# A change to a kernel

A Trainium2 kernel in raw Bass. Each change is traced through the code before it is run; then its result is given, and at the end why.

## The inputs

From the reference program:

~~~python
kernel_name = 'mk_vit_tower_postln_d2_tok_img768_r4_b79022'
~~~

The reference program's inputs, by name, type and shape:

~~~text
x: float32 [32, 3, 96, 96]
L0_tok_W: float32 [768, 192]
L0_tok_b: float32 [192]
L0_tok_positions: float32 [1, 192, 14, 14]
L0_tok_cls_embedding: float32 [1, 1, 192]
L0_attn_qkv_w: float32 [576, 192]
L0_attn_qkv_b: float32 [576]
L0_attn_ln_g: float32 [192]
L0_attn_ln_b: float32 [192]
L0_ffn_ln1_w: float32 [192]
L0_ffn_ln2_w: float32 [192]
L0_ffn_c_attn_w: float32 [576, 192]
L0_ffn_c_proj_w: float32 [192, 192]
L0_ffn_w_g: float32 [8, 192]
L0_ffn_c_fc: float32 [8, 192, 768]
L0_ffn_c_proj_e: float32 [8, 768, 192]
L1_attn_scale: float32 [12]
L1_attn_w_qkv: float32 [576, 192]
L1_attn_w_proj: float32 [192, 192]
L1_attn_b_proj: float32 [192]
L1_ffn_attn_q: float32 [4, 192, 768]
L1_ffn_attn_k: float32 [4, 192, 768]
L1_ffn_attn_v: float32 [4, 192, 768]
L1_ffn_attn_o: float32 [4, 768, 192]
L1_ffn_ffn_wi: float32 [4, 192, 768]
L1_ffn_ffn_wo: float32 [4, 768, 192]
L1_ffn_ln1: float32 [4, 192]
L1_ffn_ln2: float32 [4, 192]
L1_ffn_ln_f: float32 [192]
L1_ffn_rel_emb: float32 [32, 12]
L1_ffn_gate_w: float32 [2, 192, 8]
L1_ffn_moe_w1: float32 [2, 8, 192, 768]
L1_ffn_moe_w2: float32 [2, 8, 768, 192]
~~~

## The kernel

This version passes the check below. Parts that the changes do not touch are left out, as marked.

~~~python
from contextlib import ExitStack
import numpy as np
import concourse.bass as bass
from concourse import mybir
ALU = mybir.AluOpType
ACT = mybir.ActivationFunctionType
AX = mybir.AxisListType
F32 = mybir.dt.float32
F32R = mybir.dt.float32r
BF16 = mybir.dt.bfloat16
I32 = mybir.dt.int32
U32 = mybir.dt.uint32
# ... lines 13 to 15 left out
C = 192
KC = C // 2
H = 12
IPG = 3
TG = IPG * NTOK
G = -(-B // IPG)
T = G * TG
T_REAL = B * NTOK
PD = CIN * PATCH * PATCH
PCH = PD // 128
F = 768
FC = F // 128
E = 8
TOP_K = 2
CAP = TOP_K * T_REAL // E
CAP += CAP % 2
LAYERS = 4
MOE_LAYERS = (1, 3)
NEG = -1.0e30
LN_EPS, RMS_EPS = 1e-5, 1e-6
SMALL_D = C // H
T5_D = 64
BLOCKS = [(0, 3), (3, 3), (6, 3), (9, 2)]
NB = len(BLOCKS)
BLOCK_OF = [b for b, (g0, n) in enumerate(BLOCKS) for _ in range(n)]
TP = TG + TG % 2
CX = 2 * 128
RSQRT_SEED = 1597463007.0
NEIGH, CAUSAL, DIAG, T5 = 0, 1, 2, 3
NATT = 3 + LAYERS
# ... lines 46 to 48 left out
        self.t5 = a >= T5
# ... lines 50 to 53 left out
        self.items = self.chunks // 3
        self.proj = a != NEIGH
        self.pe_mask = not self.t5
        self.och = 128 if self.t5 else KC
        self.ochunks = H * self.d // self.och
# ... lines 59 to 64 left out
ATTS = [Att(a) for a in range(NATT)]
def stages():
    out = [("att", 0), ("att", 1), ("ffn", 0), ("att", 2)]
    for l in range(LAYERS):
        out += [("att", T5 + l), ("ffn", 1 + l)]
    return out
def ffn_runs(f):
    if f == 0:
        return list(range(E))
    return [-1] + (list(range(E)) if f - 1 in MOE_LAYERS else [])
def is_moe(f):
    return f == 0 or f - 1 in MOE_LAYERS
RUN0 = {0: 0}
for _f in range(LAYERS):
# ... lines 79 to 208 stand in the diff
FW_RING = 2
PATCH_RING = 2
K_IDENT, K_BAND, K_BLOCK, K_CAUSAL, K_DIAG, K_BEFORE, K_ONES, K_IOTA = [TG * i for i in range(8)]
K_WIDTH = 7 * TG + G * E
R_LNG, R_LNB, R_BPROJ, R_LNF, R_POS, R_TOKB = range(6)
# ... lines 214 to 219 left out
QK_SMALL = 4 * 32 * 3
# ... lines 221 to 224 left out
def tower(nc, patches, tok_w, consts, rows, gains, gains_ffn, gates_w, head_scale, bias_src, edge,
          aw_neigh, aw_causal, aw_diag, aw_t5, wo_t5, w1_all, w2_all, out):
    with ExitStack() as ctx:
# ... lines 228 to 234 left out
        held = sb("held", [TG, G, C])
        xn = sb("xn", [TG, G, CX])
        xt = sb("xt", [KC + 1, 2, 2, TG])
        xa_hi = sb("xa_hi", [128, G, TP], F32R)
        xa_lo = sb("xa_lo", [128, G, TP], F32R)
        xb = sb("xb", [128, G, TP], F32R)
# ... lines 241 to 244 left out
        row = sb("row", [TG, 6, C])
        gain = sb("gain", [KC, 2, NGAIN])
        gainf = sb("gainf", [128, 2, 1 + LAYERS])
# ... lines 248 to 257 left out
        w1_in = sb("w1_in", [128, 2, F])
        w2_in = sb("w2_in", [128, FC * C])
        w1_hi = sb("w1_hi", [128, FW_RING, 2, F], F32R)
        w1_lo = sb("w1_lo", [128, FW_RING, 2, F], F32R)
        w2_hi = sb("w2_hi", [128, FW_RING, FC, C], F32R)
        w2_lo = sb("w2_lo", [128, FW_RING, FC, C], F32R)
# ... lines 264 to 271 left out
        wide = sb("wide", [TG, NORM_RING, C])
        logit = sb("logit", [TG, G, E])
        best = sb("best", [TG, G, 8])
        best_at = sb("best_at", [TG, G, 8], U32)
        atf = sb("atf", [TG, G, 2])
        gap = sb("gap", [TG, G])
        egap = sb("egap", [TG, G])
        p1 = sb("p1", [TG, G])
        p2 = sb("p2", [TG, G])
        hot1 = sb("hot1", [TG, G, E])
        hot2 = sb("hot2", [TG, G, E])
        both = sb("both", [TG, G, E])
        cnt = sb("cnt", [TG, 2, G, E])
        cw = sb("cw", [TG, G, E])
# ... lines 286 to 296 left out
        hid_hi = sb("hid_hi", [128, 2, FC, 3 * TP], F32R)
        hid_lo = sb("hid_lo", [128, 2, FC, 3 * TP], F32R)
        hid = sb("hid", [128, 2, 3 * TP])
        ps_turn = ps("ps_turn", [128, 512])
        ps_proj = ps("ps_proj", [128, 2, 512])
        ps_score = ps("ps_score", [128, 2, 512])
        ps_pt = ps("ps_pt", [128, 512])
# ... lines 304 to 306 left out
        aw_in = [sem(f"aw_in{i}") for i in range(2)]
        fw_in = sem("fw_in")
        fw_hi = sem("fw_hi")
        fw_ready = sem("fw_ready")
        xhi_ready = sem("xhi_ready")
        hid_ready = sem("hid_ready")
        setup_done = sem("setup_done")
        aw_scaled = sem("aw_scaled")
        stats_ready = sem("stats_ready")
        norm_done = sem("norm_done")
        pool_step = sem("pool_step")
        turn_full = sem("turn_full")
        xt_ready = sem("xt_ready")
        proj_full = sem("proj_full")
        proj_taken = [sem(f"proj_taken{i}") for i in range(2)]
        score_full = sem("score_full")
        score_taken = [sem(f"score_taken{i}") for i in range(2)]
        shifted = sem("shifted")
        prob_ready = sem("prob_ready")
        pt_full = sem("pt_full")
        pt_taken = sem("pt_taken")
        o_full = sem("o_full")
        o_ready = sem("o_ready")
        gap_ready = sem("gap_ready")
        egap_ready = sem("egap_ready")
        hot_ready = sem("hot_ready")
# ... lines 333 to 339 left out
        iota = const[:, K_IOTA:K_IOTA + G * E].rearrange("p (g e) -> p g e", g=G)
# ... lines 341 to 343 left out
        aw_uses = {NEIGH: 16, DIAG: 32, CAUSAL: 16} | {T5 + l: 16 + 32 * (l + 1) for l in range(LAYERS)}
        def v_of(a):
            return v64 if ATTS[a].t5 else v16
        def unit(a, g, u):
            return (a * G + g) * 4 + u
# ... lines 349 to 353 left out
        def _(sp):
            for dst, src in ((const[:], consts), (tokw[:], tok_w), (row[:], rows), (gain[:], gains), (gainf[:], gains_ffn),
# ... lines 356 to 358 left out
                sp.dma_start(dst, src).then_inc(const_in, 16)
            def load_patch(g):
                if g >= PATCH_RING:
                    sp.wait_ge(proj_full, PROJ[(("att", 0), "TOK", g - PATCH_RING)] + 1)
                sp.dma_start(patch[:, g % PATCH_RING, :, :], patches[g]).then_inc(patch_in[g % PATCH_RING], 16)
            def load_aw(a):
                before = {DIAG: NEIGH, T5: CAUSAL}.get(a, a - 1)
                if a > CAUSAL:
                    sp.wait_ge(proj_full, last_item(PROJ, ("att", before)) + 1)
                    if a == DIAG:
                        sp.wait_ge(o_full, (NEIGH + 1) * G)
                src = (aw_neigh, aw_causal, aw_diag)[a] if a < T5 else aw_t5[a - T5]
                dst = aw_small if a in (NEIGH, DIAG) else aw_big
                sp.dma_start(dst[0:src.shape[0], 0:src.shape[1]], src).then_inc(aw_in[a % 2 if a < T5 else 1], 16)
                if a >= T5:
                    sp.dma_start(wo[:], wo_t5[a - T5]).then_inc(aw_in[1], 16)
            def load_fw(r):
                if r >= 1:
                    sp.wait_ge(fw_ready, r)
                sp.dma_start(w1_in[:].rearrange("p c n -> p (c n)"), w1_all[r]).then_inc(fw_in, 16)
                sp.dma_start(w2_in[:], w2_all[r]).then_inc(fw_in, 16)
            load_patch(0)
            load_patch(1)
            load_aw(0)
            for g in range(PATCH_RING, G):
                load_patch(g)
# ... lines 385 to 392 stand in the diff
                    after = {NEIGH: DIAG, CAUSAL: T5, DIAG: None}.get(a, a + 1)
                    if after is not None and after < NATT:
                        load_aw(after)
            for g in range(G):
                n = min(TG, T_REAL - g * TG)
                sp.wait_ge(norm_done, READY[(None, g)] + 1)
                sp.dma_start(out[g * TG:g * TG + n, :], xn[0:n, g, 0:C]).then_inc(out_done, 16)
            sp.wait_ge(out_done, 16 * G)
        @block.tensor
        def _(pe):
            def proj_bank(key):
                n = PROJ[key]
                if n >= 2:
                    pe.wait_ge(proj_taken[n % 2], n // 2)
                return ps_proj[:, n % 2, :]
            def proj_out(key):
                n = PROJ[key]
                pe.wait_ge(proj_taken[n % 2], n // 2 + 1)
# ... lines 411 to 415 left out
            def turn(st, g):
# ... lines 417 to 420 left out
                src = x if st == ("att", DIAG) else xn
# ... lines 422 to 433 left out
            def att_step(st, step):
# ... lines 435 to 441 left out
                elif kind == "TOK":
                    bank = proj_bank(key)
                    pe.wait_ge(patch_in[g % PATCH_RING], 16 * (g // PATCH_RING + 1))
                    for c in range(PCH):
                        last = pe.matmul(bank[0:TG, 0:C], patch[:, g % PATCH_RING, c, :], tokw[:, c, :],
                                         start=(c == 0), stop=(c == PCH - 1))
                    last.then_inc(proj_full, 1)
# ... lines 449 to 454 stand in the diff
                    if a == NEIGH:
                        parts = [(aw_part(a, (2 * which + i) * 2 * width, width), i) for i in range(2)]
                    else:
                        parts = [(aw_part(a, which * 2 * width, width), 0)]
                    for i in range(3):
                        m = 3 * j + i
                        terms = []
                        for w, banded in parts:
                            for c in range(2):
                                k = KC + 1 if a == NEIGH and c == 0 else KC
                                src = xband[0:k, par, c, :] if banded else xt[0:k, par, c, :]
# ... lines 466 to 470 left out
                elif kind == "V":
# ... lines 472 to 474 left out
                    at = (4 if s.t5 or a != NEIGH else 8) * (F if s.t5 else QK_SMALL)
# ... lines 476 to 541 left out
            def ffn_step(st, step):
# ... lines 543 to 563 left out
                elif kind == "U":
                    _, k, b, m = step
                    r = RUN0[f] + k
                    slot = r % FW_RING
# ... lines 568 to 570 left out
                    g0, n = BLOCKS[b]
                    if m == 0 and k == 0:
                        pe.wait_ge(xt_ready, TURNED[(st, "A", g0 + n - 1)] + 1)
# ... lines 574 to 579 left out
                elif kind == "D":
                    _, k, g = step
                    r = RUN0[f] + k
                    slot = r % FW_RING
                    bank = score_bank(key)
                    b = BLOCK_OF[g]
                    if g == BLOCKS[b][0]:
                        pe.wait_ge(hid_ready, HIDDEN[(st, "U", k, b, FC - 1)] + 1)
                    at = (g - BLOCKS[b][0]) * TP
                    for m in range(FC):
                        for i, (src, w) in enumerate(((hid_hi, w2_hi), (hid_hi, w2_lo), (hid_lo, w2_hi))):
                            last = pe.matmul(bank[0:TG, 0:C], src[:, b % 2, m, at:at + TG], w[:, slot, m, :],
                                             start=(m == 0 and i == 0), stop=(m == FC - 1 and i == 2))
# ... lines 593 to 606 stand in the diff
                n = PROJ[key]
                act.wait_ge(proj_full, n + 1)
                return ps_proj[:, n % 2, :], proj_taken[n % 2]
            def turned(st, g):
                n = TURNED[(st, "A", g)]
                act.wait_ge(turn_full, n + 1)
                if st[0] == "ffn":
                    f = st[1]
                    act.activation(xa_hi[:, g, 0:TG], ps_turn[:, 0:TG], ACT.Copy, scale=gainf[:, 0, f:f + 1])
                    act.activation(xb[:, g, 0:TG], ps_turn[:, TP:TP + TG], ACT.Copy,
                                   scale=gainf[:, 1, f:f + 1]).then_inc(xhi_ready, 1)
# ... lines 618 to 622 left out
                else:
                    last = act.activation(xt[0:KC, g % 2, :, :],
                                          ps_turn[0:KC, 0:2 * TG].rearrange("p (c n) -> p c n", c=2), ACT.Copy)
                    if st == ("att", NEIGH):
                        last = act.activation(xband[0:KC, g % 2, :, :],
                                              ps_turn[0:KC, 2 * TG:4 * TG].rearrange("p (c n) -> p c n", c=2), ACT.Copy)
                last.then_inc(xt_ready, 1)
# ... lines 630 to 689 stand in the diff
            def link(ins):
                steps[0] += 1
                ins.then_inc(pool_step, 1)
                pool.wait_ge(pool_step, steps[0])
# ... lines 694 to 738 left out
        def _(dve):
            steps = [0]
            def link(ins):
                steps[0] += 1
                ins.then_inc(dve_step, 1)
                dve.wait_ge(dve_step, steps[0])
            def tell(ins, which, value):
                ins.then_inc(which, 1)
                dve.wait_ge(which, value)
            def start_norm(key, src, rms, eps):
                n = NORMS[key]
                m = n % NORM_RING
                if rms is None:
                    rms = False
                link(dve.bn_stats(stat[:], src))
                link(dve.bn_aggr(mv[:, m, :], stat[:]))
                v, r = var[:, m:m + 1], rs[:, m:m + 1]
                if rms:
                    link(dve.scalar_tensor_tensor(out=mv[:, m, 1:2], in0=mv[:, m, 0:1], scalar=mv[:, m, 0:1],
                                                  in1=mv[:, m, 1:2], op0=ALU.mult, op1=ALU.add))
                link(dve.tensor_scalar(v, mv[:, m, 1:2], eps, None, ALU.add))
                tell(dve.tensor_scalar(r.bitcast(I32), v.bitcast(I32), -0.5, RSQRT_SEED, ALU.mult, ALU.add),
                     stats_ready, n + 1)
            def norm_slot(key):
                n = NORMS[key]
                if n >= NORM_RING:
                    dve.wait_ge(norm_done, n - NORM_RING + 1)
                return n % NORM_RING
            def take_proj(key):
                n = PROJ[key]
                dve.wait_ge(proj_full, n + 1)
                return ps_proj[:, n % 2, :], proj_taken[n % 2], n // 2 + 1
            def take_score(key):
                n = SCORE[key]
                dve.wait_ge(score_full, n + 1)
                return ps_score[:, n % 2, :], score_taken[n % 2], n // 2 + 1
            def softmax_shift(st, step, t5_units):
                a, (_, g, u) = st[1], step
                bank, taken, value = take_score((st, *step))
                scores = bank[0:TG, 0:3 * TG].rearrange("p (h k) -> p h k", h=3)
                dst = prob[:, unit(a, g, u) % 3, :, :]
                if ATTS[a].t5:
                    tell(dve.tensor_tensor(dst, scores, relbias[:, 3 * u:3 * u + 3, :], ALU.add), taken, value)
                    scores = dst
                link(dve.tensor_reduce(negmax[:], scores, AX.X, ALU.max, negate=True))
                ins = dve.tensor_tensor(dst, scores, negmax[:].unsqueeze(2).to_broadcast([TG, 3, TG]), ALU.add)
                if ATTS[a].t5:
                    tell(ins, shifted, unit(a - T5, g, u) + 1)
                else:
                    tell(ins, taken, value)
            def divide(a, g):
# ... lines 790 to 794 left out
                for b in range(2):
                    ins = dve.tensor_tensor(
# ... lines 797 to 822 left out
            def scale_weights(a):
                dve.wait_ge(aw_in[a % 2], aw_uses[a])
                n = 2 * QK_SMALL
                if a == NEIGH:
                    s = float(SMALL_D) ** -0.5
                    link(dve.tensor_scalar(aw_small[:, 0:n], aw_small[:, 0:n], 1.2 * s, None, ALU.mult))
                    ins = dve.tensor_scalar(aw_small[:, n:2 * n], aw_small[:, n:2 * n], -0.2 * s, None, ALU.mult)
                elif a == CAUSAL:
                    ins = dve.tensor_scalar(aw_big[:, 0:n], aw_big[:, 0:n], float(SMALL_D) ** -0.5, None, ALU.mult)
                else:
                    w = aw_part(DIAG, 0, QK_SMALL)[0:KC]
# ... lines 834 to 972 stand in the diff
    z = np.zeros((G * IPG, NTOK, PD), np.float32)
    p = x.reshape(B, CIN, GRID, PATCH, GRID, PATCH).transpose(0, 2, 4, 1, 3, 5).reshape(B, GRID * GRID, PD)
    z[:B, 1:] = p
    patches = z.reshape(G, TG, PCH, 128).transpose(0, 3, 2, 1)
# ... lines 977 to 1013 left out
    hs = np.broadcast_to(np.repeat(f["L1_attn_scale"], 32)[None], (KC, QK_SMALL))
# ... lines 1015 to 1072 left out
~~~

## The check

Each version is built for the chip and then run in the instruction-level simulator with its race detector on. The run must end, and the outputs must be finite and agree with the reference within bounds. A version can fail by a data race, a semaphore race, a deadlock, NaN or inf, wrong values, a read of memory that it has not written, or a refusal by the build. The simulator fills memory that was never written with NaN and refuses most reads of bytes that still belong to an earlier tile.

## Change 1, to the kernel above

~~~diff
--- before.py
+++ after.py
@@ -79,130 +79,137 @@
     RUN0[_f + 1] = RUN0[_f] + len(ffn_runs(_f))
 NRUNS = RUN0[LAYERS] + len(ffn_runs(LAYERS))
 FFN_AFTER = {CAUSAL: 0} | {T5 + l: 1 + l for l in range(LAYERS)}
-def att_order(a):
+def qkv(a, g):
+    return [(kind, g, j) for kind in ("Q", "K", "V") for j in range(ATTS[a].items)]
+def att_order(a, last_stage, follower):
     s = ATTS[a]
-    def qkv(g):
-        return [[("Q", g, j)] for j in range(s.items)] + [[("K", g, j)] for j in range(s.items)] + \
-               [[("V", g, j)] for j in range(s.items)]
+    ffn_next = follower[0] == "ffn"
     out = []
-    if a == 0:
-        out += [("TOK", 0), ("TOK", 1)]
-    out.append(("A", 0))
-    for x in qkv(0):
-        out += x
-    if a == 0:
-        out.append(("TOK", 2))
-    out.append(("A", 1))
+    if a == NEIGH:
+        out += [("SC", NEIGH), ("TOK", 0), ("TOK", 1), ("A", 0)] + qkv(a, 0) + [("TOK", 2), ("A", 1)]
+    elif last_stage[0] == "ffn":
+        out += qkv(a, 0)
     units = 4 * G
+    fill, given = [], 0
     for n in range(units + 3):
         g, u = divmod(n, 4)
         if u == 0:
             fill = []
             if s.proj and 2 <= g:
-                fill += [[("OT", g - 2, j)] for j in range(s.items)]
-            if a == 0 and g + 3 < G:
-                fill.append([("TOK", g + 3)])
-            more = qkv(g + 1) if g + 1 < G else []
+                fill += [("OT", g - 2, j) for j in range(s.items)]
+            if a == NEIGH and g + 3 < G:
+                fill.append(("TOK", g + 3))
+            more = qkv(a, g + 1) if g + 1 < G else []
             fill += more[:len(more) // 2]
             if s.proj and 2 <= g:
-                fill.append([("Y", g - 2)])
+                fill.append(("Y", g - 2))
             fill += more[len(more) // 2:]
             if a in (NEIGH, DIAG) and g >= 3:
-                fill.append([("N2", g - 3)])
+                fill.append(("N2", g - 3))
             if g + 2 < G:
-                fill.append([("A", g + 2)])
+                fill.append(("A", g + 2))
+            if ffn_next and 3 <= g < G:
+                fill.append(("next", ("A", g - 3)))
+                if follower[1] == 0 and g >= 4:
+                    fill.append(("next", ("L", g - 4)))
+            if not ffn_next and g == G - 1:
+                fill += [("next", ("A", 0)), ("next", ("A", 1))]
+            if not ffn_next and g == G:
+                fill += [("next", x) for x in qkv(follower[1], 0)]
             count, given, gap = len(fill), 0, 0
+        if n == 8 and a == NEIGH:
+            out.append(("SC", CAUSAL))
+        if n == 1 and a in FFN_AFTER:
+            out.append(("W", RUN0[FFN_AFTER[a]]))
         steps = []
         if n < units:
-            steps.append([("S", g, u)])
-        if n == 1 and a in FFN_AFTER:
-            out.append(("W", RUN0[FFN_AFTER[a]]))
+            steps.append(("S", g, u))
         if 1 <= n <= units:
-            steps.append([("E", (n - 1) // 4, (n - 1) % 4)])
+            steps.append(("E", (n - 1) // 4, (n - 1) % 4))
         if 2 <= n < units + 2:
-            steps.append([("PT", (n - 2) // 4, (n - 2) % 4)])
+            steps.append(("PT", (n - 2) // 4, (n - 2) % 4))
         if 3 <= n:
-            steps.append([("PV", (n - 3) // 4, (n - 3) % 4)])
-        gaps = 4 * len(steps)
+            steps.append(("PV", (n - 3) // 4, (n - 3) % 4))
         for x in steps:
-            out += x
-            if x[0][0] == "E":
+            out.append(x)
+            if x[0] == "E":
                 continue
             gap += 1
-            upto = -(-count * gap // 12)
-            for y in fill[given:upto]:
-                out += y
-            given = max(given, min(upto, count))
+            upto = min(-(-count * gap // 12), count)
+            out += fill[given:upto]
+            given = max(given, upto)
         if u == 3:
-            for y in fill[given:]:
-                out += y
+            out += fill[given:]
             given = count
-    for y in fill[given:]:
-        out += y
-    last = [G - 2, G - 1] if s.proj else []
-    if s.proj and ("Y", G - 2) in out:
-        last = [G - 1]
-    for g in last:
-        out += [("OT", g, j) for j in range(s.items)] + [("Y", g)]
+    out += fill[given:]
+    if s.proj:
+        out += [("OT", G - 1, j) for j in range(s.items)] + [("Y", G - 1)]
     if a in (NEIGH, DIAG):
         out += [("N2", g) for g in range(G) if ("N2", g) not in out]
     return out
-def ffn_order(f):
+def ffn_order(f, last):
     out = []
     runs = ffn_runs(f)
     before = []
+    turns = [("A", g) for g in range(G - 3, G)]
+    gates = [("L", g) for g in range(G - 4 if f == 0 else 0, G)] if is_moe(f) else []
     for k in range(len(runs)):
         for b, (g0, n) in enumerate(BLOCKS):
-            if k == 0:
-                for g in range(g0, g0 + n):
-                    out.append(("A", g))
-                    if f == 0:
-                        out.append(("L", g))
-            if f == 0 and (k, b) == (0, 1):
-                out += [("U", k, b, m) for m in range(FC)]
-                for g in range(g0 + n, G):
-                    out += [("A", g), ("L", g)]
-                out += [("CNT",), ("GATE",)] + before
-                before = []
-            else:
-                for m in range(FC):
-                    out.append(("U", k, b, m))
-                    if m and before:
-                        out.append(before.pop(0))
-                    if m == 0 and b == 1 and k + 1 < len(runs):
-                        out.append(("W", RUN0[f] + k + 1))
-            if f == 0 and (k, b) == (0, 1):
-                out.append(("W", RUN0[f] + 1))
+            for m in range(FC):
+                out.append(("U", k, b, m))
+                if turns and m != 1:
+                    out.append(turns.pop(0))
+                if gates and (b > 0 or m > 1):
+                    out.append(gates.pop(0))
+                if m % 2 and before and not (f == 0 and (k, b) == (0, 1)):
+                    out.append(before.pop(0))
+                if f == 0 and (k, b) == (0, 1):
+                    out += {0: [("CNT",)], 1: [("SC", DIAG)], 2: [("GATE",)], 4: before}.get(m, [])
+                    if m == 4:
+                        before = []
+                if m == 0 and b == 1 and k + 1 < len(runs) and not (f == 0 and k == 0):
+                    out.append(("W", RUN0[f] + k + 1))
+                if (f, k, b, m) == (0, 0, 1, 3):
+                    out.append(("W", RUN0[f] + 1))
+                if not last and k == len(runs) - 1 and b == NB - 1 and m in (2, 4):
+                    out.append(("next", ("A", m // 2 - 1)))
             out += before
             before = [("D", k, g) for g in range(g0, g0 + n)]
             if f and is_moe(f) and (k, b) == (0, NB - 1):
-                out += [("L", g) for g in range(G)] + [("GATE",)]
+                out += [("GATE",)]
     out += before
-    if f == LAYERS:
+    if last:
         out += [("N2", g) for g in range(G)]
-    seen = set()
-    return [x for x in out if x not in seen and not seen.add(x)]
-def order(stage):
-    return att_order(stage[1]) if stage[0] == "att" else ffn_order(stage[1])
+    return out
+def program():
+    every = stages()
+    out = []
+    for i, st in enumerate(every):
+        follower = every[i + 1] if i + 1 < len(every) else None
+        steps = att_order(st[1], every[i - 1], follower) if st[0] == "att" else ffn_order(st[1], follower is None)
+        for x in steps:
+            out.append((follower, x[1]) if x[0] == "next" else (st, x))
+    return out
+PROGRAM = program()
 def numbered():
     proj, score, turned, ready, norms, hidden = {}, {}, {}, {}, {}, {}
     every = stages()
-    for st, after in zip(every, every[1:] + [None]):
-        for step in order(st):
-            key = (st, *step)
-            if step[0] in ("TOK", "Q", "K", "V", "OT", "Y", "U"):
-                proj[key] = len(proj)
-                if step[0] == "U":
-                    hidden[key] = len(hidden)
-            elif step[0] in ("S", "L", "CNT", "D"):
-                score[key] = len(score)
-            elif step[0] == "A":
-                turned[key] = len(turned)
-            if step[0] in ("TOK", "Y", "N2") or (st == ("att", NEIGH) and step[0] == "PV" and step[2] == 3) \
-                    or (step[0] == "D" and step[1] == len(ffn_runs(st[1])) - 1):
-                g = step[2] if step[0] == "D" else step[1]
-                norms[(st, step[0], g)] = len(norms)
-                ready[(st if step[0] == "TOK" else after, g)] = len(norms) - 1
+    after = dict(zip(every, every[1:] + [None]))
+    for st, step in PROGRAM:
+        key = (st, *step)
+        if step[0] in ("TOK", "Q", "K", "V", "OT", "Y", "U"):
+            proj[key] = len(proj)
+            if step[0] == "U":
+                hidden[key] = len(hidden)
+        elif step[0] in ("S", "L", "CNT", "D"):
+            score[key] = len(score)
+        elif step[0] == "A":
+            turned[key] = len(turned)
+        if step[0] in ("TOK", "Y", "N2") or (st == ("att", NEIGH) and step[0] == "PV" and step[2] == 3) \
+                or (step[0] == "D" and step[1] == len(ffn_runs(st[1])) - 1):
+            g = step[2] if step[0] == "D" else step[1]
+            norms[(st, step[0], g)] = len(norms)
+            ready[(st if step[0] == "TOK" else after[st], g)] = len(norms) - 1
     return proj, score, turned, ready, norms, hidden
 PROJ, SCORE, TURNED, READY, NORMS, HIDDEN = numbered()
 NORM_RING = 6
@@ -385,8 +392,8 @@
             load_aw(1)
             load_fw(0)
             for st in stages():
-                for step in order(st):
-                    if step[0] == "W" and step[1] + 1 < NRUNS:
+                for at, step in PROGRAM:
+                    if at == st and step[0] == "W" and step[1] + 1 < NRUNS:
                         load_fw(step[1] + 1)
                 if st[0] == "att":
                     a = st[1]
@@ -449,6 +456,10 @@
                 elif kind in ("Q", "K"):
                     j = step[2]
                     bank = proj_bank(key)
+                    if step == ("Q", 0, 0):
+                        pe.wait_ge(aw_in[a % 2 if a < T5 else 1], aw_uses[a])
+                        if a < T5:
+                            pe.wait_ge(aw_scaled, a + 1)
                     pe.wait_ge(xt_ready, TURNED[(st, "A", g)] + 1)
                     width = F if s.t5 else QK_SMALL
                     which = 0 if kind == "Q" else 1
@@ -593,14 +604,8 @@
                     last.then_inc(score_full, 1)
             pe.wait_ge(const_in, 16 * NCONST)
             pe.wait_ge(setup_done, 1)
-            for st in stages():
-                if st[0] == "att":
-                    a = st[1]
-                    pe.wait_ge(aw_in[a % 2 if a < T5 else 1], aw_uses[a])
-                    if a < T5:
-                        pe.wait_ge(aw_scaled, a + 1)
-                for step in order(st):
-                    (att_step if st[0] == "att" else ffn_step)(st, step)
+            for st, step in PROGRAM:
+                (att_step if st[0] == "att" else ffn_step)(st, step)
         @block.scalar
         def _(act):
             def take_proj(key):
@@ -630,60 +635,59 @@
             act.wait_ge(const_in, 16 * NCONST)
             act.wait_ge(setup_done, 1)
             gates = 0
-            for st in stages():
-                for step in order(st):
-                    kind = step[0]
-                    key = (st, *step)
-                    if kind == "A":
-                        turned(st, step[1])
-                    elif kind in ("Q", "K"):
-                        bank, taken = take_proj(key)
-                        j = step[2]
-                        dst = qt if kind == "Q" else kt
-                        act.activation(dst[:, step[1] % 2, 3 * j:3 * j + 3, :],
-                                       bank[:, 0:3 * TG].rearrange("p (c n) -> p c n", c=3), ACT.Copy).then_inc(taken, 1)
-                    elif kind == "E":
-                        _, g, u = step
-                        a = st[1]
-                        n = SCORE[(st, "S", g, u)]
-                        if ATTS[a].t5:
-                            act.wait_ge(shifted, unit(a - T5, g, u) + 1)
-                        else:
-                            act.wait_ge(score_taken[n % 2], n // 2 + 1)
-                        act.activation(prob[:, unit(a, g, u) % 3, :, :], prob[:, unit(a, g, u) % 3, :, :], ACT.Exp).then_inc(prob_ready, 1)
-                    elif kind == "PT":
-                        _, g, u = step
-                        act.wait_ge(pt_full, unit(st[1], g, u) + 1)
-                        act.activation(probt[:, u % 2, :, :], ps_pt[0:TG, 0:3 * TG].rearrange("p (c n) -> p c n", c=3),
-                                       ACT.Copy).then_inc(pt_taken, 1)
-                    elif kind == "OT":
-                        bank, taken = take_proj(key)
-                        _, g, j = step
-                        s = ATTS[st[1]]
-                        n = s.ochunks // s.items
-                        act.activation(ot[0:s.och, j * n:(j + 1) * n, :],
-                                       bank[0:s.och, 0:n * TG].rearrange("p (c n) -> p c n", c=n),
-                                       ACT.Copy).then_inc(taken, 1)
-                    elif kind == "GATE":
-                        gates += 1
-                        act.wait_ge(gap_ready, gates)
-                        act.activation(egap[:], gap[:], ACT.Exp).then_inc(egap_ready, 1)
-                    elif kind == "U":
-                        bank, taken = take_proj(key)
-                        _, k, b, m = step
-                        n = BLOCKS[b][1] * TP
-                        h = HIDDEN[key]
-                        func = ACT.Relu if ffn_runs(st[1])[k] < 0 else ACT.Gelu
-                        if h >= 2:
-                            act.wait_ge(hid_ready, h - 1)
-                        act.activation(hid[:, h % 2, 0:n], bank[:, 0:n], func)
-                        act.activation(hid_hi[:, b % 2, m, 0:n], bank[:, 0:n], func).then_inc(taken, 1)
-                    elif kind == "W":
-                        r = step[1]
-                        act.wait_ge(fw_in, 32 * (r + 1))
-                        act.activation(w1_hi[:, r % FW_RING, :, :], w1_in[:], ACT.Copy)
-                        act.activation(w2_hi[:, r % FW_RING, :, :].rearrange("p m c -> p (m c)"), w2_in[:],
-                                       ACT.Copy).then_inc(fw_hi, 1)
+            for st, step in PROGRAM:
+                kind = step[0]
+                key = (st, *step)
+                if kind == "A":
+                    turned(st, step[1])
+                elif kind in ("Q", "K"):
+                    bank, taken = take_proj(key)
+                    j = step[2]
+                    dst = qt if kind == "Q" else kt
+                    act.activation(dst[:, step[1] % 2, 3 * j:3 * j + 3, :],
+                                   bank[:, 0:3 * TG].rearrange("p (c n) -> p c n", c=3), ACT.Copy).then_inc(taken, 1)
+                elif kind == "E":
+                    _, g, u = step
+                    a = st[1]
+                    n = SCORE[(st, "S", g, u)]
+                    if ATTS[a].t5:
+                        act.wait_ge(shifted, unit(a - T5, g, u) + 1)
+                    else:
+                        act.wait_ge(score_taken[n % 2], n // 2 + 1)
+                    act.activation(prob[:, unit(a, g, u) % 3, :, :], prob[:, unit(a, g, u) % 3, :, :], ACT.Exp).then_inc(prob_ready, 1)
+                elif kind == "PT":
+                    _, g, u = step
+                    act.wait_ge(pt_full, unit(st[1], g, u) + 1)
+                    act.activation(probt[:, u % 2, :, :], ps_pt[0:TG, 0:3 * TG].rearrange("p (c n) -> p c n", c=3),
+                                   ACT.Copy).then_inc(pt_taken, 1)
+                elif kind == "OT":
+                    bank, taken = take_proj(key)
+                    _, g, j = step
+                    s = ATTS[st[1]]
+                    n = s.ochunks // s.items
+                    act.activation(ot[0:s.och, j * n:(j + 1) * n, :],
+                                   bank[0:s.och, 0:n * TG].rearrange("p (c n) -> p c n", c=n),
+                                   ACT.Copy).then_inc(taken, 1)
+                elif kind == "GATE":
+                    gates += 1
+                    act.wait_ge(gap_ready, gates)
+                    act.activation(egap[:], gap[:], ACT.Exp).then_inc(egap_ready, 1)
+                elif kind == "U":
+                    bank, taken = take_proj(key)
+                    _, k, b, m = step
+                    n = BLOCKS[b][1] * TP
+                    h = HIDDEN[key]
+                    func = ACT.Relu if ffn_runs(st[1])[k] < 0 else ACT.Gelu
+                    if h >= 2:
+                        act.wait_ge(hid_ready, h - 1)
+                    act.activation(hid[:, h % 2, 0:n], bank[:, 0:n], func)
+                    act.activation(hid_hi[:, b % 2, m, 0:n], bank[:, 0:n], func).then_inc(taken, 1)
+                elif kind == "W":
+                    r = step[1]
+                    act.wait_ge(fw_in, 32 * (r + 1))
+                    act.activation(w1_hi[:, r % FW_RING, :, :], w1_in[:], ACT.Copy)
+                    act.activation(w2_hi[:, r % FW_RING, :, :].rearrange("p m c -> p (m c)"), w2_in[:],
+                                   ACT.Copy).then_inc(fw_hi, 1)
         @block.gpsimd
         def _(pool):
             steps = [0]
@@ -834,139 +838,138 @@
                     ins = dve.tensor_tensor(w, w, hscale[:].unsqueeze(1).to_broadcast([KC, 2, QK_SMALL]), ALU.mult)
                 tell(ins, aw_scaled, a + 1)
             gates = 0
-            for st in stages():
-                if st[0] == "att" and st[1] < T5:
-                    scale_weights(st[1])
-                for step in order(st):
-                    kind = step[0]
-                    key = (st, *step)
-                    if kind == "TOK":
-                        g = step[1]
-                        bank, taken, value = take_proj(key)
-                        tell(dve.tensor_tensor(x[:, g, :], bank[0:TG, 0:C], row[:, R_POS, :], ALU.add), taken, value)
-                        norm_slot((st, "TOK", g))
-                        start_norm((st, "TOK", g), x[:, g, :], False, LN_EPS)
-                    elif kind == "A" and st[0] == "ffn":
-                        g, f = step[1], st[1]
-                        n = TURNED[key]
-                        dve.wait_ge(xhi_ready, sum(1 for k, v in TURNED.items() if k[0][0] == "ffn" and v <= n))
+            for st, step in PROGRAM:
+                kind = step[0]
+                key = (st, *step)
+                if kind == "SC":
+                    scale_weights(step[1])
+                elif kind == "TOK":
+                    g = step[1]
+                    bank, taken, value = take_proj(key)
+                    tell(dve.tensor_tensor(x[:, g, :], bank[0:TG, 0:C], row[:, R_POS, :], ALU.add), taken, value)
+                    norm_slot((st, "TOK", g))
+                    start_norm((st, "TOK", g), x[:, g, :], False, LN_EPS)
+                elif kind == "A" and st[0] == "ffn":
+                    g, f = step[1], st[1]
+                    n = TURNED[key]
+                    dve.wait_ge(xhi_ready, sum(1 for k, v in TURNED.items() if k[0][0] == "ffn" and v <= n))
+                    link(dve.scalar_tensor_tensor(
+                        out=xa_lo[:, g, 0:TG], in0=ps_turn[:, 0:TG], scalar=gainf[:, 0, f:f + 1],
+                        in1=xa_hi[:, g, 0:TG].bitcast(F32), op0=ALU.mult, op1=ALU.subtract))
+                    tell(dve.scalar_tensor_tensor(
+                        out=xb[64:128, g, 0:TG], in0=ps_turn[64:128, TP:TP + TG], scalar=gainf[64:128, 1, f:f + 1],
+                        in1=xb[64:128, g, 0:TG].bitcast(F32), op0=ALU.mult, op1=ALU.subtract), xt_ready, n + 1)
+                elif kind == "W":
+                    r = step[1]
+                    dve.wait_ge(fw_hi, r + 1)
+                    slot = r % FW_RING
+                    link(dve.tensor_tensor(w1_lo[:, slot, 0, :], w1_in[:, 0, :],
+                                           w1_hi[:, slot, 0, :].bitcast(F32), ALU.subtract))
+                    link(dve.tensor_tensor(w1_lo[0:64, slot, 1, :], w1_in[0:64, 1, :],
+                                           w1_hi[0:64, slot, 1, :].bitcast(F32), ALU.subtract))
+                    tell(dve.tensor_tensor(w2_lo[:, slot, :, :].rearrange("p m c -> p (m c)"), w2_in[:],
+                                           w2_hi[:, slot, :, :].rearrange("p m c -> p (m c)").bitcast(F32),
+                                           ALU.subtract), fw_ready, r + 1)
+                elif kind == "U":
+                    _, k, b, m = step
+                    n, h = BLOCKS[b][1] * TP, HIDDEN[key]
+                    dve.wait_ge(proj_taken[PROJ[key] % 2], PROJ[key] // 2 + 1)
+                    tell(dve.tensor_tensor(hid_lo[:, b % 2, m, 0:n], hid[:, h % 2, 0:n],
+                                           hid_hi[:, b % 2, m, 0:n].bitcast(F32), ALU.subtract), hid_ready, h + 1)
+                elif kind == "V":
+                    _, g, j = step
+                    bank, taken, value = take_proj(key)
+                    s = ATTS[st[1]]
+                    hs = H // s.items
+                    if s.t5:
+                        link(dve.memset(v64[:, (st[1] * G + g) % 3, j * hs:(j + 1) * hs, s.d:s.d + 1], 1.0))
+                    tell(dve.tensor_copy(v_of(st[1])[:, (st[1] * G + g) % 3, j * hs:(j + 1) * hs, 0:s.d],
+                                         bank[0:TG, 0:hs * s.d].rearrange("p (h d) -> p h d", h=hs)), taken, value)
+                elif kind == "S":
+                    softmax_shift(st, step, 0)
+                elif kind == "PV" and step[2] == 3:
+                    g = step[1]
+                    divide(st[1], g)
+                    if st[1] == NEIGH:
+                        m = norm_slot((st, "PV", g))
+                        link(dve.tensor_tensor(wide[:, m, :], o[:, g % 2, 0:C], x[:, g, :], ALU.add))
+                        start_norm((st, "PV", g), wide[:, m, :], False, LN_EPS)
+                elif kind == "Y":
+                    g, a = step[1], st[1]
+                    bank, taken, value = take_proj(key)
+                    y = bank[0:TG, 0:C]
+                    m = norm_slot((st, "Y", g))
+                    if a == DIAG:
+                        tell(dve.scalar_tensor_tensor(out=wide[:, m, :], in0=x[:, g, :], scalar=2.0, in1=y,
+                                                      op0=ALU.mult, op1=ALU.add), taken, value)
+                        link(dve.tensor_tensor(wide[:, m, :], wide[:, m, :], row[:, R_BPROJ, :], ALU.add))
+                        start_norm((st, "Y", g), wide[:, m, :], False, LN_EPS)
+                    else:
+                        tell(dve.tensor_tensor(x[:, g, :], y, x[:, g, :], ALU.add), taken, value)
+                        start_norm((st, "Y", g), x[:, g, :], a >= T5, RMS_EPS if a >= T5 else LN_EPS)
+                elif kind == "N2":
+                    g = step[1]
+                    before = "PV" if st == ("att", NEIGH) else "Y" if st[0] == "att" else "D"
+                    dve.wait_ge(norm_done, NORMS[(st, before, g)] + 1)
+                    norm_slot((st, "N2", g))
+                    rms = st == ("att", DIAG)
+                    src = held[:, g, :] if st[0] == "ffn" else x[:, g, :]
+                    start_norm((st, "N2", g), src, rms, RMS_EPS if rms else LN_EPS)
+                elif kind == "L":
+                    g = step[1]
+                    bank, taken, value = take_score(key)
+                    tell(dve.tensor_copy(logit[:, g, :], bank[0:TG, 0:E]), taken, value)
+                    link(dve.max(best[:, g, :], logit[:, g, :]))
+                    link(dve.max_index(best_at[:, g, :], best[:, g, :], logit[:, g, :]))
+                    if g == G - 1:
+                        link(dve.tensor_copy(atf[:], best_at[:, :, 0:2]))
+                        for k, hot in enumerate((hot1, hot2)):
+                            link(dve.tensor_tensor(hot[:], iota, atf[:, :, k:k + 1].to_broadcast([TG, G, E]),
+                                                   ALU.is_equal))
+                        if st[1] == 0:
+                            tell(dve.tensor_tensor(both[:], hot1[:], hot2[:], ALU.add), hot_ready, 1)
+                elif kind == "CNT":
+                    bank, taken, value = take_score(key)
+                    tell(dve.tensor_copy(cnt[:].rearrange("p a g e -> p (a g e)"), bank[0:TG, 0:2 * G * E]),
+                         taken, value)
+                    for g in range(1, G - 1):
+                        link(dve.tensor_tensor(cnt[:, 1, g, :], cnt[:, 1, g, :], cnt[:, 1, g - 1, :], ALU.add))
+                    link(dve.tensor_tensor(cnt[:, 0, 1:G, :], cnt[:, 0, 1:G, :], cnt[:, 1, 0:G - 1, :], ALU.add))
+                elif kind == "GATE":
+                    gates += 1
+                    tell(dve.tensor_tensor(gap[:], best[:, :, 1], best[:, :, 0], ALU.subtract), gap_ready, gates)
+                    dve.wait_ge(egap_ready, gates)
+                    link(dve.tensor_scalar(p1[:], egap[:], 1.0, None, ALU.add))
+                    link(dve.reciprocal(p1[:], p1[:]))
+                    link(dve.tensor_tensor(p2[:], p1[:], egap[:], ALU.mult))
+                    link(dve.tensor_tensor(hot1[:], hot1[:], p1[:].unsqueeze(2).to_broadcast([TG, G, E]), ALU.mult))
+                    link(dve.tensor_tensor(hot2[:], hot2[:], p2[:].unsqueeze(2).to_broadcast([TG, G, E]), ALU.mult))
+                    link(dve.tensor_tensor(cw[:], hot1[:], hot2[:], ALU.add))
+                    if st[1] == 0:
                         link(dve.scalar_tensor_tensor(
-                            out=xa_lo[:, g, 0:TG], in0=ps_turn[:, 0:TG], scalar=gainf[:, 0, f:f + 1],
-                            in1=xa_hi[:, g, 0:TG].bitcast(F32), op0=ALU.mult, op1=ALU.subtract))
-                        tell(dve.scalar_tensor_tensor(
-                            out=xb[64:128, g, 0:TG], in0=ps_turn[64:128, TP:TP + TG], scalar=gainf[64:128, 1, f:f + 1],
-                            in1=xb[64:128, g, 0:TG].bitcast(F32), op0=ALU.mult, op1=ALU.subtract), xt_ready, n + 1)
-                    elif kind == "W":
-                        r = step[1]
-                        dve.wait_ge(fw_hi, r + 1)
-                        slot = r % FW_RING
-                        link(dve.tensor_tensor(w1_lo[:, slot, 0, :], w1_in[:, 0, :],
-                                               w1_hi[:, slot, 0, :].bitcast(F32), ALU.subtract))
-                        link(dve.tensor_tensor(w1_lo[0:64, slot, 1, :], w1_in[0:64, 1, :],
-                                               w1_hi[0:64, slot, 1, :].bitcast(F32), ALU.subtract))
-                        tell(dve.tensor_tensor(w2_lo[:, slot, :, :].rearrange("p m c -> p (m c)"), w2_in[:],
-                                               w2_hi[:, slot, :, :].rearrange("p m c -> p (m c)").bitcast(F32),
-                                               ALU.subtract), fw_ready, r + 1)
-                    elif kind == "U":
-                        _, k, b, m = step
-                        n, h = BLOCKS[b][1] * TP, HIDDEN[key]
-                        dve.wait_ge(proj_taken[PROJ[key] % 2], PROJ[key] // 2 + 1)
-                        tell(dve.tensor_tensor(hid_lo[:, b % 2, m, 0:n], hid[:, h % 2, 0:n],
-                                               hid_hi[:, b % 2, m, 0:n].bitcast(F32), ALU.subtract), hid_ready, h + 1)
-                    elif kind == "V":
-                        _, g, j = step
-                        bank, taken, value = take_proj(key)
-                        s = ATTS[st[1]]
-                        hs = H // s.items
-                        if s.t5:
-                            link(dve.memset(v64[:, (st[1] * G + g) % 3, j * hs:(j + 1) * hs, s.d:s.d + 1], 1.0))
-                        tell(dve.tensor_copy(v_of(st[1])[:, (st[1] * G + g) % 3, j * hs:(j + 1) * hs, 0:s.d],
-                                             bank[0:TG, 0:hs * s.d].rearrange("p (h d) -> p h d", h=hs)), taken, value)
-                    elif kind == "S":
-                        softmax_shift(st, step, 0)
-                    elif kind == "PV" and step[2] == 3:
-                        g = step[1]
-                        divide(st[1], g)
-                        if st[1] == NEIGH:
-                            m = norm_slot((st, "PV", g))
-                            link(dve.tensor_tensor(wide[:, m, :], o[:, g % 2, 0:C], x[:, g, :], ALU.add))
-                            start_norm((st, "PV", g), wide[:, m, :], False, LN_EPS)
-                    elif kind == "Y":
-                        g, a = step[1], st[1]
-                        bank, taken, value = take_proj(key)
-                        y = bank[0:TG, 0:C]
-                        m = norm_slot((st, "Y", g))
-                        if a == DIAG:
-                            tell(dve.scalar_tensor_tensor(out=wide[:, m, :], in0=x[:, g, :], scalar=2.0, in1=y,
-                                                          op0=ALU.mult, op1=ALU.add), taken, value)
-                            link(dve.tensor_tensor(wide[:, m, :], wide[:, m, :], row[:, R_BPROJ, :], ALU.add))
-                            start_norm((st, "Y", g), wide[:, m, :], False, LN_EPS)
+                            out=cw[:].rearrange("p g e -> p (g e)"),
+                            in0=cnt[:, 0, :, :].rearrange("p g e -> p (g e)"), scalar=float(CAP),
+                            in1=cw[:].rearrange("p g e -> p (g e)"), op0=ALU.is_lt, op1=ALU.mult))
+                elif kind == "D":
+                    _, k, g = step
+                    f = st[1]
+                    runs = ffn_runs(f)
+                    bank, taken, value = take_score(key)
+                    e = runs[k]
+                    if e < 0:
+                        ins = dve.tensor_tensor(x[:, g, :], bank[0:TG, 0:C], x[:, g, :], ALU.add)
+                    else:
+                        ins = dve.scalar_tensor_tensor(out=x[:, g, :], in0=bank[0:TG, 0:C],
+                                                       scalar=cw[:, g, e:e + 1], in1=x[:, g, :], op0=ALU.mult,
+                                                       op1=ALU.add)
+                    tell(ins, taken, value)
+                    if k == len(runs) - 1:
+                        m = norm_slot((st, "D", g))
+                        if f == 0:
+                            link(dve.tensor_tensor(wide[:, m, :], held[:, g, :], x[:, g, :], ALU.add))
+                            start_norm((st, "D", g), wide[:, m, :], False, LN_EPS)
                         else:
-                            tell(dve.tensor_tensor(x[:, g, :], y, x[:, g, :], ALU.add), taken, value)
-                            start_norm((st, "Y", g), x[:, g, :], a >= T5, RMS_EPS if a >= T5 else LN_EPS)
-                    elif kind == "N2":
-                        g = step[1]
-                        before = "PV" if st == ("att", NEIGH) else "Y" if st[0] == "att" else "D"
-                        dve.wait_ge(norm_done, NORMS[(st, before, g)] + 1)
-                        norm_slot((st, "N2", g))
-                        rms = st == ("att", DIAG)
-                        src = held[:, g, :] if st[0] == "ffn" else x[:, g, :]
-                        start_norm((st, "N2", g), src, rms, RMS_EPS if rms else LN_EPS)
-                    elif kind == "L":
-                        g = step[1]
-                        bank, taken, value = take_score(key)
-                        tell(dve.tensor_copy(logit[:, g, :], bank[0:TG, 0:E]), taken, value)
-                        link(dve.max(best[:, g, :], logit[:, g, :]))
-                        link(dve.max_index(best_at[:, g, :], best[:, g, :], logit[:, g, :]))
-                        if g == G - 1:
-                            link(dve.tensor_copy(atf[:], best_at[:, :, 0:2]))
-                            for k, hot in enumerate((hot1, hot2)):
-                                link(dve.tensor_tensor(hot[:], iota, atf[:, :, k:k + 1].to_broadcast([TG, G, E]),
-                                                       ALU.is_equal))
-                            if st[1] == 0:
-                                tell(dve.tensor_tensor(both[:], hot1[:], hot2[:], ALU.add), hot_ready, 1)
-                    elif kind == "CNT":
-                        bank, taken, value = take_score(key)
-                        tell(dve.tensor_copy(cnt[:].rearrange("p a g e -> p (a g e)"), bank[0:TG, 0:2 * G * E]),
-                             taken, value)
-                        for g in range(1, G - 1):
-                            link(dve.tensor_tensor(cnt[:, 1, g, :], cnt[:, 1, g, :], cnt[:, 1, g - 1, :], ALU.add))
-                        link(dve.tensor_tensor(cnt[:, 0, 1:G, :], cnt[:, 0, 1:G, :], cnt[:, 1, 0:G - 1, :], ALU.add))
-                    elif kind == "GATE":
-                        gates += 1
-                        tell(dve.tensor_tensor(gap[:], best[:, :, 1], best[:, :, 0], ALU.subtract), gap_ready, gates)
-                        dve.wait_ge(egap_ready, gates)
-                        link(dve.tensor_scalar(p1[:], egap[:], 1.0, None, ALU.add))
-                        link(dve.reciprocal(p1[:], p1[:]))
-                        link(dve.tensor_tensor(p2[:], p1[:], egap[:], ALU.mult))
-                        link(dve.tensor_tensor(hot1[:], hot1[:], p1[:].unsqueeze(2).to_broadcast([TG, G, E]), ALU.mult))
-                        link(dve.tensor_tensor(hot2[:], hot2[:], p2[:].unsqueeze(2).to_broadcast([TG, G, E]), ALU.mult))
-                        link(dve.tensor_tensor(cw[:], hot1[:], hot2[:], ALU.add))
-                        if st[1] == 0:
-                            link(dve.scalar_tensor_tensor(
-                                out=cw[:].rearrange("p g e -> p (g e)"),
-                                in0=cnt[:, 0, :, :].rearrange("p g e -> p (g e)"), scalar=float(CAP),
-                                in1=cw[:].rearrange("p g e -> p (g e)"), op0=ALU.is_lt, op1=ALU.mult))
-                    elif kind == "D":
-                        _, k, g = step
-                        f = st[1]
-                        runs = ffn_runs(f)
-                        bank, taken, value = take_score(key)
-                        e = runs[k]
-                        if e < 0:
-                            ins = dve.tensor_tensor(x[:, g, :], bank[0:TG, 0:C], x[:, g, :], ALU.add)
-                        else:
-                            ins = dve.scalar_tensor_tensor(out=x[:, g, :], in0=bank[0:TG, 0:C],
-                                                           scalar=cw[:, g, e:e + 1], in1=x[:, g, :], op0=ALU.mult,
-                                                           op1=ALU.add)
-                        tell(ins, taken, value)
-                        if k == len(runs) - 1:
-                            m = norm_slot((st, "D", g))
-                            if f == 0:
-                                link(dve.tensor_tensor(wide[:, m, :], held[:, g, :], x[:, g, :], ALU.add))
-                                start_norm((st, "D", g), wide[:, m, :], False, LN_EPS)
-                            else:
-                                start_norm((st, "D", g), x[:, g, :], True, RMS_EPS)
+                            start_norm((st, "D", g), x[:, g, :], True, RMS_EPS)
 def lay_out(inp):
     f = {k: np.asarray(v) for k, v in inp.items()}
     x = f["x"]
~~~

### Trace

1. Inventory, in diff order.
   - Hunk 1: `att_order` takes its neighbours and emits `("next", ...)` and `("SC", a)` steps. `ffn_order` moves A, L, CNT, GATE, D and W. One flat `PROGRAM` replaces `order(stage)`, and `numbered()` walks it. This touches the numbering of `ps_proj`, `ps_score` and `ps_turn`.
   - Hunk 2 (SP): W steps are picked from `PROGRAM` by stage.
   - Hunk 3 (PE): the `aw_in` and `aw_scaled` waits move to step `("Q", 0, 0)`.
   - Hunk 4 (PE): flat loop.
   - Hunk 5 (ACT): flat loop, bodies unchanged.
   - Hunk 6 (DVE): `scale_weights` is now called by step `SC` instead of at stage start.

2. Sizes. `BLOCKS` sums to 3+3+3+2, so G = 11 and `units` = 44. `n` runs 0..46. `PATCH_RING` = 2.

3. Which A and L steps exist? CAUSAL is followed by ffn 0. For g = 3..10 it emits next A(0)..A(7), and for g = 4..10 it emits next L(0)..L(6). `ffn_order` adds A(8..10) and, for f = 0, L(7..10). Nothing is missing or doubled. In block 0 the order is U0 A8, U1, U2 A9 L7, U3 A10 L8, U4 L9, U5 L10. Each L follows its A, and U of block 2 waits for A(8), which is already issued.

4. Could next A read an xn that is not yet normalised? Y(g-2) stands in the fill of g, so Y(0) is in g = 2 and next A(0) in g = 3. For NEIGH and DIAG, N2(0) is in g = 3, while next A(0) and A(1) come in g = 10. `READY` is keyed on the following stage. The body of `turn` is partly left out, so its wait is not visible.

5. Do the early projections overwrite `qt`, `kt` or `xt`? Next Q(0) writes `qt[:, 0]`, which g = 10 also uses. S(10,3) is issued at n = 43 and next Q at n = 44 or later. ACT waits `proj_full` of that Q, and the Trainium skill's TensorE page states that matmuls start and complete in program order, so S(10,3) has finished. `xt[:, 0]` is last read by qkv(10), emitted in the g = 9 fill, ahead of next A(0). V of CAUSAL g = 0 uses slot 11 % 3 = 2, last read by PV of g = 8. These close.

6. FFN weight ring. W(k+1) stands after U(k,1,0). ACT has waited `proj_full` of that U by then, and every D(k-1, ·) was emitted in block 0 of run k: three pops at m = 1, 3, 5, the rest by `out += before`. The slot is free. For f = 0, W(1) at (0,1,3) writes slot 1, never used before. In ffn 0 block 1, CNT at m = 0, GATE at m = 2 and the D steps at m = 4 keep `cw` written before its read.

7. Now the moved `SC` steps, with their waits. `SC NEIGH` comes first: DVE waits `aw_in[0] >= 16`. SP issues `load_patch(0)`, `load_patch(1)`, `load_aw(0)` with no wait before them. This one is met.

8. `SC CAUSAL`: `if n == 8 and a == NEIGH: out.append(("SC", CAUSAL))`. DVE calls `scale_weights(CAUSAL)`, whose first line is `dve.wait_ge(aw_in[a % 2], aw_uses[a])`, that is `aw_in[1] >= 16`. Who adds to `aw_in[1]`? Only `load_aw(1)` and, later, the T5 loads. On SP the order is:
   - `load_patch(0)`, `load_patch(1)`, `load_aw(0)`
   - `for g in range(PATCH_RING, G): load_patch(g)`, g = 2..10
   - `load_aw(1)`
   
   Each `load_patch(g)` first does `sp.wait_ge(proj_full, PROJ[(("att", 0), "TOK", g - PATCH_RING)] + 1)`. The last one, g = 10, waits for TOK(8).

9. When does PE reach TOK(8)? TOK(0), TOK(1), TOK(2) are in the prologue. Then `if a == NEIGH and g + 3 < G: fill.append(("TOK", g + 3))` gives TOK(3) at g = 0, TOK(4) at g = 1, and so on to TOK(8) at g = 5, which is n = 20..23. So `load_aw(1)` cannot issue until PE is past n = 20.

10. Can PE reach n = 20 while DVE stands at n = 8? In NEIGH the SCORE numbers are S units 0, 1, 2, ... DVE has taken units 0..7 and stops ahead of unit 8. `ps_score` has two banks, released by `score_taken`, which only DVE raises (`tell(ins, taken, value)` in `softmax_shift`). The body of `score_bank` is left out, but another printed chain also binds. PT of unit 8 needs its exponentials. ACT's E(2,0) does `act.wait_ge(score_taken[n % 2], n // 2 + 1)` with n = 8, i.e. `score_taken[0] >= 5`; DVE has given only 4 (units 0, 2, 4, 6). ACT therefore stops there and evacuates no later Q or K.

11. Printed PE side: `proj_bank` does `pe.wait_ge(proj_taken[n % 2], n // 2)`. DVE takes no TOK or V after n = 8 and ACT takes no Q or K after E(2,0). Two banks give PE at most two more projections after the first untaken one. Between n = 9 and TOK(8) lie the Q, K and V of several groups plus TOK(5), TOK(6) and TOK(7). PE must stop well before TOK(8).

12. The cycle: DVE waits `aw_in[1]`; SP waits `proj_full` for an early patch at or below TOK(8); PE waits `proj_taken` or `score_taken`; ACT waits `score_taken[0]`; both lead back to DVE. Could another SP path issue `load_aw(1)`? No: it is a single call after the patch loop, and the SP queue runs its waits in program order. Formerly `scale_weights(CAUSAL)` ran only at the CAUSAL stage, after all TOK steps, so the load was always reachable.

13. Remaining place: `SC DIAG` in ffn 0. `load_aw(DIAG)` waits the last NEIGH projection and `o_full >= 11`, both past. `aw_in[0]` reaches 32. It would be met. The gpsimd body and `last_item` are left out, and no verdict rests on them.

14. Weighing: the ring, slot and ordering questions in the printed lines close. The wait at n = 8 fails on every schedule, because its producer DMA sits behind nine patch loads that need TOK(8) at n = 20. The forecast is a hang inside the first attention stage, before any output.

Verdict before the run: it deadlocks (chance of passing: 3 in 100).

### Result

The version deadlocked.

~~~text
DeadlockException: Deadlock detected!
simulate(): machine quiescent with 30 timeline(s) still parked — deadlock:
  core 0 I-19210: parked on SemWait { wait: SyncWait { sync_type: semaphore, id: 121, ant_name: Some("score_taken0"), wait_mode: sem_ge_imm, wait_value: Some(5), wait_reg: None }, receive_overhead_ns: 8 }
  core 0 I-24433: parked on SemWait { wait: SyncWait { sync_type: semaphore, id: 112, ant_name: Some("stats_ready"), wait_mode: sem_ge_imm, wait_value: Some(7), wait_reg: None }, receive_overhead_ns: 35 }
[cut]
~~~

## Trying a fix

Steps 8 to 12 found it. The parked wait on score_taken0 for 5 is ACT's E(2,0) of step 10; stats_ready for 7 is likely Pool after six norms, TOK(0) to TOK(4) and PV(0,3). The rest is cut. load_aw(1) must precede the patch loop.

~~~diff
--- before.py
+++ after.py
@@ -388,7 +388,7 @@
             load_patch(1)
             load_aw(0)
+            load_aw(1)
             for g in range(PATCH_RING, G):
                 load_patch(g)
-            load_aw(1)
             load_fw(0)
             for st in stages():
~~~

load_aw(1) waits on nothing and is the first writer of aw_big, so aw_in[1] reaches 16 whatever PE does, and SC CAUSAL at n = 8 goes on. The DMA count and every semaphore total stay the same; the T5 loads still wait for CAUSAL's last projection. The remaining risk is a later fault that the early hang hid, in the turns and projections moved across stages or in the left-out Pool code. Chance of passing: 82 in 100.

The patched version passed the check.

The run confirms that the wait at `SC CAUSAL` can now be met; the patched version was not run on a chip. The patch cures the fault and gives up no part of the change. "load_aw(1) must precede the patch loop" is too strict: any place ahead of the first patch load whose wait needs DVE past `SC CAUSAL` would do, and so would emitting `("SC", CAUSAL)` after TOK(8); neither was tested. Naming Pool behind the second message line guesses at left-out code.

## Why change 1 failed

The rule, from the code: a wait cannot be met when its only producer sits, in one queue's program order, behind waits that need the waiting engine to advance. Before the change CAUSAL's weights were scaled at the start of the CAUSAL stage, when every patch load could already have been issued. The cycle consists of real semaphore waits, so a chip would hang too (not run).

The trace in hindsight. The forecast was right, and by the right cause. Steps 8 to 10 decided it.

Step 6 is false in "every D(k-1, ·) was emitted in block 0 of run k: three pops": only the last block's two D steps remain there, popped at m = 1 and 3; the others came earlier. Its conclusion on the slot stands.

Step 11's "two more projections after the first untaken one" should be one. Step 11 also places TOK(5) between n = 9 and TOK(8); it heads the fill of g = 2 and is emitted at n = 8, right after S(2,0), so it is itself the first projection that DVE leaves untaken. The stop before TOK(8) stands.

Step 4 left the wait in `turn` open as unprinted, and step 10 set aside `score_bank`; neither carries the verdict. The patched version, which keeps the rest of the change, settles both doubts for the simulator.

To carry over. When a step that waits is moved earlier, find where the producer of that wait, here a load, stands in its own queue and check that every wait ahead of it can be met while the moved step is still blocked.
